# A change to a kernel

A Trainium2 kernel in raw Bass. Each change is traced through the code before it is run; then its result is given, and at the end why.

## The inputs

From the reference program:

~~~python
kernel_name = 'mk_flamingo_gated_d2_seqx_r4_70f2af'
~~~

The reference program's inputs, by name, type and shape:

~~~text
x: float32 [4, 512, 256]
ctx_1024: float32 [4, 64, 256]
mask_1x1xSxS2_ik0: int32 [1, 1, 512, 64]
g_xattn: float32 [2]
g_ffn: float32 [2]
L0_xattn_Wq: float32 [256, 256]
L0_xattn_Wk: float32 [256, 256]
L0_xattn_Wv: float32 [256, 256]
L0_xattn_Wo: float32 [256, 256]
L0_ffn_Wr: float32 [256, 8]
L0_ffn_br: float32 [8]
L0_ffn_W1: float32 [8, 256, 1024]
L0_ffn_b1: float32 [8, 1024]
L0_ffn_W2: float32 [8, 1024, 512]
L0_ffn_b2: float32 [8, 512]
L0_ffn_W3: float32 [8, 512, 256]
L0_ffn_b3: float32 [8, 256]
L1_xattn_Wq_w: float32 [256, 256]
L1_xattn_Wq_b: float32 [256]
L1_xattn_Wk_w: float32 [256, 256]
L1_xattn_Wk_b: float32 [256]
L1_xattn_Wv_w: float32 [256, 256]
L1_xattn_Wv_b: float32 [256]
L1_xattn_Wo_w: float32 [256, 256]
L1_xattn_Wo_b: float32 [256]
L1_ffn_gate_w: float32 [2, 256]
L1_ffn_w1: float32 [2, 256, 1024]
L1_ffn_b1: float32 [2, 1024]
L1_ffn_w2: float32 [2, 1024, 256]
L1_ffn_b2: float32 [2, 256]
L1_ffn_sw1: float32 [256, 1024]
L1_ffn_sb1: float32 [1024]
L1_ffn_sw2: float32 [1024, 256]
L1_ffn_sb2: float32 [256]
~~~

## The kernel

This version passes the check below. Parts that the changes do not touch are left out, as marked.

~~~python
import numpy as np
from contextlib import ExitStack
import concourse.bass as bass
from concourse import mybir
F32 = mybir.dt.float32
F32R = mybir.dt.float32r
BF16 = mybir.dt.bfloat16
I32 = mybir.dt.int32
ALU = mybir.AluOpType
ACT = mybir.ActivationFunctionType
AX = mybir.AxisListType
B, S, D = 4, 512, 256
# ... lines 13 to 15 left out
P = 128
T = B * S
# ... lines 18 to 22 left out
E0, F1, F2 = 8, 1024, 512
E1, FH = 2, 1024
M1, M2, MH = F1 // P, F2 // P, FH // P
SLOT = 256
HALVES = SLOT // P
SLOTS0 = T // SLOT + E0 - 1
# ... lines 29 to 34 left out
BITS = 4
HIDDEN_BANKS = (2, 3, 6, 7)
DRAIN_UNITS = 3
def f32(ap):
    return ap.bitcast(F32)
# ... lines 40 to 88 left out
def sigmoid_attention(nc, k, io):
    QUADS = PAIRS // C
    NORMS = [(0, 0), (1, 0), (2, 0), (3, 0), (0, 1), (1, 1), (2, 1), (3, 1)]
    NTH = {n: i for i, n in enumerate(NORMS)}
# ... lines 93 to 95 left out
    ctx = ExitStack()
    with ctx:
        def sb(name, shape, dt=F32):
            return ctx.enter_context(nc.sbuf_tensor(f"a_{name}", shape, dt))
        def sem(name):
            k["spent"].append(nc.alloc_semaphore(name=f"a_{name}"))
            return k["spent"][-1]
# ... lines 103 to 132 left out
        bn_ok, mv_ok, rs_ok, ln_step = sem("bn_ok"), sem("mv_ok"), sem("rs_ok"), sem("ln_step")
        n1_ok, t1_done, th1_ok, tl1_ok = (sem(n) for n in ("n1_ok", "t1_done", "th1_ok", "tl1_ok"))
# ... lines 135 to 137 left out
        y_done, y_used, lg_done, lg_ok = (sem(n) for n in ("y_done", "y_used", "lg_done", "lg_ok"))
# ... lines 139 to 173 left out
        def _(pool):
# ... lines 175 to 216 left out
            for q in range(1, LAST):
                b, kind = NORMS[q]
# ... lines 219 to 235 left out
        def _(act):
# ... lines 237 to 239 left out
            def q_hi(b):
                act.wait_ge(q_done, b + 1)
                if b >= 2:
                    act.wait_ge(s_done, PAIRS * (b - 1))
                nc.scalar.activation(qT_hi[:, b % 2], ps[:, 2:4, :], ACT.Copy).then_inc(qh_ok, 1)
# ... lines 245 to 285 left out
            def spread(j):
                for a in range(2):
                    r = slice(2 * HD * j, 2 * HD * (j + 1))
                    nc.scalar.activation(kz_hi[r, :, :, j, a, :].rearrange("p c b n -> p (c b) n"),
                                         kT[r].rearrange("p c b n -> p (c b) n"), ACT.Copy, scale=odd[r, a:a + 1]).then_inc(kzh_ok, 1)
# ... lines 291 to 320 left out
        def _(dve):
            def statistics(b, kind):
                q = NTH[b, kind]
                if kind == 0:
                    for i in range(TB):
                        last = nc.vector.bn_stats(ln_st[:, i, :], k["x"][:, b * TB + i, :])
                    last.then_inc(bn_ok, 1)
                dve.wait_ge(bn_ok, 3 * q + 1)
                for i in range(TB):
                    last = nc.vector.bn_aggr(ln_mv[:, q, i, :], ln_st[:, i, :])
                last.then_inc(bn_ok, 1)
                dve.wait_ge(bn_ok, 3 * q + 2)
                nc.vector.tensor_scalar(ln_var[:], ln_mv[:, q, :, 1], EPS, None, ALU.add).then_inc(bn_ok, 1)
                dve.wait_ge(bn_ok, 3 * q + 3)
                nc.vector.tensor_scalar(ln_rstd[:, q].bitcast(I32), ln_var[:].bitcast(I32), -0.5, float(RSQRT_SEED),
                                        ALU.mult, ALU.add).then_inc(mv_ok, 1)
                dve.wait_ge(mv_ok, q + 1)
                if kind or not b:
                    normalise_on_vector(nc, dve, ln_mv[:, q], ln_var[:], last_tmp[:], ln_rstd[:, q], ln_shift[:, q], last_step,
                                        b + kind).then_inc(rs_ok, 1)
            def norm_1(b):
                dve.wait_ge(x_ld[b], 16)
                statistics(b, 0)
# ... lines 344 to 448 left out
        def _(pe):
            def input_T(b):
                if b:
                    pe.wait_ge(n1_ok, b)
                    pe.wait_ge(tl1_ok, b)
                else:
                    pe.wait_ge(n0_ok, 2)
                if b >= 3:
                    pe.wait_ge(th2_ok, b - 2)
                for c in range(C):
                    for i in range(TB):
                        last = nc.tensor.transpose(ps[:, c, i * P:(i + 1) * P], xq[:, i, c * P:(c + 1) * P], k["ident"][:])
                last.then_inc(t1_done, 1)
# ... lines 462 to 493 left out
                        last = nc.tensor.transpose(ps[:, c, i * P:(i + 1) * P], k["xn"][:, b * TB + i, c * P:(c + 1) * P], k["ident"][:])
# ... lines 495 to 551 left out
            for s in range(B + 1):
# ... lines 553 to 563 left out
                if 2 <= s < B:
                    pe.wait_ge(tl1_ok, min(s + 2, B))
# ... lines 566 to 582 left out
def softmax_attention(nc, k, io):
    NORMS = [(0, 0), (1, 0), (2, 0), (3, 0), (0, 1), (1, 1), (2, 1), (3, 1)]
    NTH = {n: i for i, n in enumerate(NORMS)}
# ... lines 586 to 592 left out
    ctx = ExitStack()
    with ctx:
        def sb(name, shape, dt=F32):
            return ctx.enter_context(nc.sbuf_tensor(f"s_{name}", shape, dt))
        def sem(name):
            return ctx.enter_context(nc.semaphore(f"s_{name}"))
# ... lines 599 to 621 left out
        bn_ok, mv_ok, rs_ok, ln_step = sem("bn_ok"), sem("mv_ok"), sem("rs_ok"), sem("ln_step")
        n1_ok, t1_done, th1_ok, tl1_ok = (sem(n) for n in ("n1_ok", "t1_done", "th1_ok", "tl1_ok"))
# ... lines 624 to 628 left out
        y_done, y_used, lg_done, lg_ok = (sem(n) for n in ("y_done", "y_used", "lg_done", "lg_ok"))
        fb_ld, f1_ld, f2_ld = sem("fb_ld"), [sem(f"f1_ld{h}") for h in range(2)], [sem(f"f2_ld{h}") for h in range(2)]
        f1h_ok, f1l_ok, f2h_ok, f2l_ok = (sem(n) for n in ("f1h_ok", "f1l_ok", "f2h_ok", "f2l_ok"))
        u_hb, u_relu, u_hh, u_hl, u_y, u_used = (sem(n) for n in ("u_hb", "u_relu", "u_hh", "u_hl", "u_y", "u_used"))
        WQ, WO = range(2)
        ps = k["ps"]
        kb_ld, ctxh_ok, ctxl_ok, kwh_ok, kwl_ok, kp_done, kT_ok, kzh_ok, kzl_ok, vp_done, vz_ok = (
# ... lines 636 to 641 stand in the diff
        plain = pT[:].rearrange("p j n -> p (j n)")
        kT, kT_hi = (plain[:, a * B * C * KEYS:(a + 1) * B * C * KEYS] for a in range(2))
        kT_lo = oT_lo[:, 0, :]
# ... lines 645 to 652 left out
        block = ctx.enter_context(nc.Block(no_gpsimd_drain=True))
        @block.sync
        def _(sp):
            sp.dma_start(bk[:], io["bk"]).then_inc(kb_ld, 16)
            sp.dma_start(bv[:], io["bv"]).then_inc(kb_ld, 16)
            sp.wait_ge(bo0, 1)
            sp.dma_start(bo[0:1, :], io["bo"]).then_inc(c_ld, 16)
            sp.dma_start(mask_i[:], io["mask"]).then_inc(c_ld, 16)
            sp.dma_start(rw[:], io["rw"][1]).then_inc(c_ld, 16)
            sp.dma_start(bq[:], io["bq"]).then_inc(fb_ld, 16)
            sp.dma_start(k["fb1"][:], io["fb1"]).then_inc(fb_ld, 16)
# ... lines 664 to 670 left out
        def _(pool):
            def gather(b):
                for t in range(b * TB, (b + 1) * TB):
                    pool.indirect_dma_start(out=k["xn"][:, t, :], out_offset=None, in_=k["ys0"],
                                            in_offset=bass.IndirectOffsetOnAxis(ap=k["back0"][:, t:t + 1], axis=0)).then_inc(yg_ok[b], 16)
            def spread(b):
                for c in range(C):
                    last = nc.gpsimd.tensor_tensor(kz_lo[:, b, c].rearrange("p (h n) -> p h n", n=KEYS),
                                                   by_head(f32(kT_lo))[:, b * C + c:b * C + c + 1, :].to_broadcast([P, HPC, KEYS]),
# ... lines 680 to 692 stand in the diff
                if n < NT:
                    pool.wait_ge(mx_ok, n + 1)
                    nc.gpsimd.tensor_tensor(sc[:, n % 3], sc[:, n % 3], top[:, n % 2, :, None].to_broadcast([P, HEADS, KEYS]),
                                            ALU.subtract).then_inc(sub_ok, 1)
# ... lines 697 to 700 left out
                if 1 <= n < B:
                    spread(n)
                if n in W1_AT:
                    h = W1_AT.index(n)
                    pool.wait_ge(f1h_ok, h + 1)
                    nc.gpsimd.tensor_tensor(sw1_lo(h), f32(sw1_lo(h)), f32(sw1_hi(h)), ALU.subtract).then_inc(f1l_ok, 1)
            for h in range(2):
                pool.wait_ge(f2h_ok, h + 1)
                nc.gpsimd.tensor_tensor(sw2_lo(h), f32(sw2_lo(h)), f32(sw2_hi(h)), ALU.subtract).then_inc(f2l_ok, 1)
        @block.scalar
        def _(act):
            def norm(b, kind, out, done):
                q = NTH[b, kind]
                act.wait_ge(rs_ok, q + 1)
# ... lines 715 to 718 left out
            def norm_1(b):
                if b:
                    act.wait_ge(t1_done, b)
                norm(b, 0, xq, n1_ok)
            def transposed_hi(b, done, ok):
                act.wait_ge(done, b + 1)
                nc.scalar.activation(k["xT_hi"][:, :, b * S:(b + 1) * S], ps[:, 0:2, :], ACT.Copy).then_inc(ok, 1)
            def q_hi(b):
                act.wait_ge(q_done, b + 1)
                if b >= 2:
                    act.wait_ge(s_done, TB * (b - 1))
                for m in range(C):
                    last = nc.scalar.activation(qT_hi[:, b % 2, m], ps[:, 2 + m, :], ACT.Identity, bias=bq[:, m:m + 1])
                last.then_inc(qh_ok, 1)
# ... lines 733 to 754 left out
            act.wait_ge(kTh_ok, 1)
            for h in range(HPC):
                nc.scalar.activation(of_head(kz_hi, h), by_head(kT_hi), ACT.Copy, scale=k["head_rows"][:, h:h + 1]).then_inc(kzh_ok, 1)
# ... lines 758 to 769 stand in the diff
                    q_hi(b + 1)
                if r == 3 and 0 <= b - 1 < B:
# ... lines 772 to 787 left out
                if r == 1 and b + 2 < B:
                    norm_1(b + 2)
                if r == 2 and 0 <= b - 2 < B:
                    norm(b - 2, 1, k["xn"][:, (b - 2) * TB:(b - 1) * TB, :], n2_ok)
                if r == 3 and b + 2 < B:
                    transposed_hi(b + 2, t1_done, th1_ok)
# ... lines 794 to 797 left out
                        nc.scalar.activation(sw2_hi(h), f32(sw2_lo(h)), ACT.Copy).then_inc(f2h_ok, 1)
                if n in FIRST:
# ... lines 800 to 806 stand in the diff
                last.then_inc(bn_ok, 1)
                dve.wait_ge(bn_ok, 3 * q + 1)
# ... lines 809 to 814 stand in the diff
                nc.vector.tensor_scalar(ln_rstd[:, q].bitcast(I32), ln_var[:].bitcast(I32), -0.5, float(RSQRT_SEED),
                                        ALU.mult, ALU.add).then_inc(mv_ok, 1)
# ... lines 817 to 823 stand in the diff
                                               in1=xb, op0=ALU.mult, op1=ALU.add).then_inc(xa_ok, 1)
                if b == 0:
# ... lines 826 to 832 stand in the diff
                                        f32(k["xT_hi"][:, :, b * S:(b + 1) * S]), ALU.subtract).then_inc(tl, 1)
            def q_lo(b):
                dve.wait_ge(qh_ok, b + 1)
                for m in range(C):
                    last = nc.vector.scalar_tensor_tensor(out=qT_lo[:, b % 2, m], in0=ps[:, 2 + m, :], scalar=bq[:, m:m + 1],
                                                          in1=f32(qT_hi[:, b % 2, m]), op0=ALU.add, op1=ALU.subtract)
# ... lines 839 to 857 left out
            def residual(b):
                dve.wait_ge(y_done, b + 1)
                xb = k["x"][:, b * TB:(b + 1) * TB, :]
                nc.vector.scalar_tensor_tensor(out=xb, in0=ps[:, 0:2, :].rearrange("p a (t d) -> p (a t) d", d=D), scalar=k["tg"][:, 1:2],
                                               in1=xb, op0=ALU.mult, op1=ALU.add).then_inc(y_used, 1)
                dve.wait_ge(y_used, b + 1)
# ... lines 864 to 867 left out
            def hidden(u):
                if u:
                    dve.wait_ge(u_y, HALVES * u)
                for m in range(MH):
# ... lines 872 to 875 left out
                    nc.vector.tensor_tensor(uh_lo[:, m], u32[:, m % TB, :], f32(uh_hi[:, m]), ALU.subtract).then_inc(u_hl, 1)
            def add_shared(u):
                for t in range(HALVES):
                    dve.wait_ge(u_y, HALVES * u + t + 1)
                    x_tile = k["x"][:, u * HALVES + t, :]
# ... lines 881 to 883 left out
            nc.vector.tensor_tensor(ctx_lo.rearrange("p c b t n -> p (c b) t n"),
                                    k["ctx_raw"][:].rearrange("p c b n -> p (c b) n")[:, :, None, :].to_broadcast([P, C * B, 2, KEYS]),
                                    f32(ctx_hi.rearrange("p c b t n -> p (c b) t n")), ALU.subtract).then_inc(ctxl_ok, 1)
            for w in range(2):
                dve.wait_ge(kwh_ok, w + 1)
                nc.vector.tensor_tensor(kw_lo[:, w], w_raw[:, w], f32(kw_hi[:, w]), ALU.subtract).then_inc(kwl_ok, 1)
            for w in range(2):
                dve.wait_ge(wh_ok, w + 1)
                nc.vector.tensor_tensor(w_lo[:, w], w_raw[:, 2 + w], f32(w_hi[:, w]), ALU.subtract).then_inc(wl_ok, 1)
# ... lines 893 to 897 left out
            nc.vector.tensor_tensor(rw_lo[:], rw[:], f32(rw_hi[:]), ALU.subtract).then_inc(cst_ok, 1)
            nc.vector.tensor_tensor(bo_lo[:], bo[:], f32(bo_hi[:]), ALU.subtract).then_inc(cst_ok, 1)
            nc.vector.tensor_copy(ones_r[:].rearrange("p (a n) -> p a n", a=2), cap[:, 0:1, :].to_broadcast([P, 2, KEYS])).then_inc(cst_ok, 1)
            dve.wait_ge(cst_ok, 6)
# ... lines 902 to 910 stand in the diff
                src = value_rows(b).rearrange("p (j a d) -> p j a d", a=2, d=HD)
                for a in range(2):
                    r = slice(a * KEYS, (a + 1) * KEYS)
# ... lines 914 to 920 stand in the diff
            dve.wait_ge(cap_ok, 2)
            for n in range(TICKS):
                b, r = divmod(n, TB)
                if n < NT:
# ... lines 925 to 938 stand in the diff
                    if b + 2 < B:
                        transposed_lo(b + 2, th1_ok, tl1_ok)
                    if 0 <= b - 1 < B:
                        dve.wait_ge(oh_ok, b)
                        nc.vector.tensor_tensor(oT_lo[:], ps[:, 2:4, :], f32(oT_hi[:]), ALU.subtract).then_inc(ol_ok, 1)
# ... lines 944 to 950 left out
        def _(pe):
            def input_T(b):
                pe.wait_ge(n1_ok, b + 1)
                if b:
                    pe.wait_ge(tl1_ok, b)
                for c in range(C):
                    for i in range(TB):
                        last = nc.tensor.transpose(ps[:, c, i * P:(i + 1) * P], xq[:, i, c * P:(c + 1) * P], k["ident"][:])
                last.then_inc(t1_done, 1)
            def q_proj(b):
                pe.wait_ge(tl1_ok, b + 1)
# ... lines 962 to 1017 left out
                        last = nc.tensor.transpose(ps[:, c, i * P:(i + 1) * P], k["xn"][:, b * TB + i, c * P:(c + 1) * P], k["ident"][:])
# ... lines 1019 to 1042 left out
            def second_layer(u):
                pe.wait_ge(f2l_ok, 2)
                for t in range(HALVES):
                    if u:
                        pe.wait_ge(u_used, HALVES * (u - 1) + t + 1)
# ... lines 1048 to 1059 left out
            for m in range(C):
                for c in range(C):
                    w = slice(m * P, (m + 1) * P)
# ... lines 1063 to 1075 stand in the diff
            pe.wait_ge(cst_ok, 6)
            pe.wait_ge(kzh_ok, HPC)
            scores(0)
            for n in range(TICKS):
# ... lines 1080 to 1091 left out
                if r == 0:
                    if b + 1 < B:
                        q_proj(b + 1)
                    if 0 <= b - 2 < B:
                        pe.wait_ge(tl1_ok, min(b + 2, B))
# ... lines 1097 to 1099 left out
                if r == 1 and 0 <= b - 3 < B:
                    if b == 3:
                        pe.wait_ge(y_used, b - 1)
                    logits(b - 3)
                if r == 2 and b + 2 < B:
                    if b >= 2:
                        pe.wait_ge(y_used, b - 1)
# ... lines 1107 to 1109 left out
                if r == 3 and 0 <= b - 2 < B:
                    pe.wait_ge(tl1_ok, min(b + 3, B))
                    pe.wait_ge(y_used, b - 1)
# ... lines 1113 to 1123 left out
def routing_steps(nc, k, L, sb, sem):
    E = E1 if L else E0
# ... lines 1126 to 1139 left out
    over = sb("over", [P, E, T // SLOT])
    slots = sb("slots", [P, E])
# ... lines 1142 to 1148 left out
        sem(n) for n in ("r_chain", "consts", "oh_ok", "pre_ok", "pos_ok", "scat", "meta_ok"))
# ... lines 1150 to 1152 left out
    def on_pool(pool, meanwhile):
# ... lines 1154 to 1166 left out
        for t in range(NT):
            pool.indirect_dma_start(out=xs, out_offset=bass.IndirectOffsetOnAxis(ap=pos[:, t:t + 1], axis=0),
                                    in_=k["xn"][:, t, :], in_offset=None).then_inc(scat, 16)
# ... lines 1170 to 1174 left out
    def on_dve(dve, between=lambda step: None):
# ... lines 1176 to 1187 left out
        if L:
            link(nc.vector.tensor_reduce(top[:], lg[:], AX.X, ALU.max))
            nc.vector.tensor_tensor(eq[:], lg[:], top[:, :, None].to_broadcast([P, NT, E]), ALU.subtract).then_inc(exp_step, 1)
# ... lines 1191 to 1214 left out
        link(nc.vector.tensor_tensor(tot, tot, slots[:, :, None].to_broadcast([P, E, NT]), ALU.add))
# ... lines 1216 to 1226 left out
def slots_of(nc, eng, meta, e, most):
    word = eng.value_load(meta[0:1, bass.ds(e, 1)], min_val=0, max_val=(((E0 << BITS) + most) << BITS) + most)
    why = "the table is built with these bounds"
    n0 = nc.s_assert_within(eng.snap(word & ((1 << BITS) - 1)), 0, most - 1, skip_runtime_bounds_check_because=why)
    n1 = nc.s_assert_within(eng.snap((word >> BITS) & ((1 << BITS) - 1)), 0, most, skip_runtime_bounds_check_because=why)
    v = nc.s_assert_within(eng.snap(word >> 2 * BITS), 0, E0, skip_runtime_bounds_check_because=why)
    return n0, n1, v
def experts_phase(nc, k, io):
    BL = M1 + M2
    ctx = ExitStack()
    with ctx:
        def sb(name, shape, dt=F32):
            return ctx.enter_context(nc.sbuf_tensor(f"e_{name}", shape, dt))
        def sem(name):
            return ctx.enter_context(nc.semaphore(f"e_{name}"))
        w1_raw, w2_raw, w3_raw = sb("w1_raw", [P, M1, C, P]), sb("w2_raw", [P, M2, M1, P]), sb("w3_raw", [P, M2, D])
        w1_hi, w2_hi, w3_hi = sb("w1_hi", [P, M1, C, P], F32R), sb("w2_hi", [P, M2, M1, P], F32R), sb("w3_hi", [P, M2, D], F32R)
        w1_lo, w2_lo, w3_lo = sb("w1_lo", [P, M1, C, P], F32R), sb("w2_lo", [P, M2, M1, P], F32R), sb("w3_lo", [P, M2, D], F32R)
# ... lines 1245 to 1265 stand in the diff
        ps, meta, xs, ys = k["ps"], k["meta0"], k["xs0"], k["ys0"]
        vz = k["vz"]
        LAST, UNITS = B - 1, T // SLOT
# ... lines 1269 to 1271 left out
        step, over = sb("r_step", [P, UNITS]), sb("r_over", [P, E0, UNITS])
        slots, some, ends, seen, ones, word = (sb(n, [P, w]) for n, w in (
            ("r_slots", E0), ("r_some", E0), ("r_ends", E0 + 1), ("r_prior", E0 + 1), ("r_ones", E0), ("r_word", E0)))
        spare, count = sb("r_spare", [P, E0]), sb("r_count", [P, SLOTS0 + 1])
        past, rowf = sb("r_past", [P, SLOTS0 + 1, E0]), sb("r_rowf", [P, SLOTS0 + 1])
        rows = sb("r_rows", [1, SLOTS0 + 1], I32)
        skip, visit, visit_ok = sb("r_skip", [P, SLOTS0 + 1, E0]), sb("r_visit", [1, SLOTS0 + 1], I32), sem("visit_ok")
        bounds, posy = sb("r_bounds", [P, E0]), sb("r_posy", [P, NT])
        after, gone = sb("r_after", [P, NT, E0]), sb("r_gone", [P, NT])
        consts, r_link, r_oh_ok, r_ranked, r_pos_ok, meta_ok, rows_ok = (
            sem(n) for n in ("consts", "r_link", "r_oh_ok", "r_ranked", "r_pos_ok", "meta_ok", "rows_ok"))
        CONSTS = UNITS + SLOTS0 + 1 + E0 + 4
# ... lines 1284 to 1296 stand in the diff
                        cols = slice(h * M2 // 2, (h + 1) * M2 // 2)
                        sp.dma_start(w2_raw[:, cols], io["W2"][bass.ds(e * P, P), cols]).then_inc(w2_ld[h], 16)
                    sp.wait_ge(w3l_ok, v + 1)
                    sp.dma_start(w3_raw[:], io["W3"][bass.ds(e * P, P)]).then_inc(w3_ld, 16)
                sp.end_ifs()
# ... lines 1302 to 1307 stand in the diff
            sp.wait_ge(fw_st, 16 * 2 * (E1 + 1))
        @block.gpsimd
        def _(pool):
            def bucket_of(s):
                block = pool.value_load(rows[0:1, bass.ds(s, 1)], min_val=0, max_val=E0 * UNITS)
                return xs[bass.ds(block * SLOT, SLOT), :].rearrange("(t p) d -> p t d", p=P)
            def result_of(s):
                return ys[bass.ds((s + 1) * SLOT, SLOT), :].rearrange("(t p) d -> p t d", p=P)
            def slot(s, e=None):
                pool.wait_ge(gt_done, s + 1)
                pool.dma_start(xg[:], bucket_of(s + 1)).then_inc(xg_ld, 16)
# ... lines 1319 to 1325 stand in the diff
            nc.gpsimd.memset(ends[:, 0:1], 0.0).then_inc(consts, 1)
            nc.gpsimd.memset(seen[:, 0:1], 0.0).then_inc(consts, 1)
            nc.gpsimd.memset(meta[:], 0).then_inc(consts, 1)
            for e in range(E0):
                nc.gpsimd.memset(bounds[:, e:e + 1], float((e + 1) * T)).then_inc(consts, 1)
            for j in range(SLOTS0 + 1):
                nc.gpsimd.memset(count[:, j:j + 1], float(j)).then_inc(consts, 1)
            pool.wait_ge(r_pos_ok, 1)
            for t in range(LAST * TB, NT):
                pool.indirect_dma_start(out=xs, out_offset=bass.IndirectOffsetOnAxis(ap=k["pos0"][:, t:t + 1], axis=0),
# ... lines 1336 to 1348 stand in the diff
                with pool.If(n0 < n1):
                    slot(n0, e)
                    with pool.If(n0 + 1 < n1):
                        with pool.Fori(n0 + 1, n1) as s:
                            slot(s)
# ... lines 1354 to 1361 stand in the diff
                for m in range(BL):
                    act.wait_ge(hb_done, s * BL + m + 2)
                    act.wait_ge(hl_ok, s * BL + m + 1)
                    nc.scalar.activation(h32[:, m % RING], ps[:, HIDDEN_BANKS[m % RING], 0:SLOT], ACT.Gelu,
                                         bias=be[:, m:m + 1]).then_inc(gelu_ok, 1)
                    if v is not None and m in W2_AT:
                        i = W2_AT.index(m)
                        if i % 2 == 0:
                            act.wait_ge(w2_ld[i // 2], 16 * v + 16)
                        nc.scalar.activation(w2_hi[:, i], w2_raw[:, i], ACT.Copy).then_inc(w2h_ok, 1)
                    if v is not None and m == W3_AT:
                        act.wait_ge(w3_ld, 16 * v + 16)
                        act.wait_ge(y_done, (s + 1) * HALVES + 1)
                        nc.scalar.activation(w3_hi[:], w3_raw[:], ACT.Copy).then_inc(w3h_ok, 1)
                    if m == M1 - 1:
# ... lines 1377 to 1380 left out
            act.sem_inc(gelu_ok, RING)
# ... lines 1382 to 1384 left out
            def first_weights(v):
                act.wait_ge(w1_ld, 16 * v + 16)
# ... lines 1387 to 1389 left out
            act.wait_ge(zero_ok, 1)
            first_weights(0)
            transposed(0)
            act.wait_ge(meta_ok, 3)
            with act.Fori(0, E0) as e:
# ... lines 1395 to 1401 stand in the diff
                            slot(s)
                    act.end_ifs()
# ... lines 1404 to 1406 left out
        def _(dve):
            def transposed(s):
                dve.wait_ge(gh_ok, s + 1)
                nc.vector.tensor_tensor(gT_lo[:], ps[:, 0, :].rearrange("p (c n) -> p c n", c=C), f32(gT_hi[:]),
                                        ALU.subtract).then_inc(gl_ok, 1)
            def finish(s, loads):
                dve.wait_ge(b3_ld, 16 * loads)
                dve.wait_ge(y_st, 16 * s + 16)
                for t in range(HALVES):
                    dve.wait_ge(y_done, HALVES * s + t + 2)
                    nc.vector.tensor_tensor(yo[:, t], ps[:, 4 + t, 0:D], b3e[:], ALU.add).then_inc(y_used, 1)
            def slot(s, v, first):
                for m in range(BL):
                    n = s * BL + m
                    dve.wait_ge(gelu_ok, n + 1 + RING)
                    nc.vector.tensor_copy(h_hi[:, m], h32[:, m % RING]).then_inc(hh_ok, 1)
                    dve.wait_ge(hh_ok, n + 1)
# ... lines 1424 to 1439 stand in the diff
                nonlocal links
                links += 1
                ins.then_inc(r_link, 1)
# ... lines 1443 to 1451 left out
            link(nc.vector.tensor_reduce(slots[:], over[:], AX.X, ALU.add))
            link(nc.vector.tensor_scalar(some[:], slots[:], 0.0, None, ALU.is_gt))
            link(nc.vector.tensor_tensor_scan(ends[:, 1:E0 + 1], ones[:], slots[:], 0.0, ALU.mult, ALU.add))
# ... lines 1455 to 1462 left out
            link(nc.vector.tensor_scalar(spare[:], slots[:], -1.0, float(UNITS), ALU.mult, ALU.add))
            link(nc.vector.tensor_tensor(past[:], count[:, :, None].to_broadcast([P, SLOTS0 + 1, E0]),
                                         ends[:, None, 1:E0 + 1].to_broadcast([P, SLOTS0 + 1, E0]), ALU.is_ge))
            link(nc.vector.tensor_tensor(skip[:], past[:], spare[:, None, :].to_broadcast([P, SLOTS0 + 1, E0]), ALU.mult))
# ... lines 1467 to 1469 left out
            link(nc.vector.tensor_tensor(past[:], past[:], some[:, None, :].to_broadcast([P, SLOTS0 + 1, E0]), ALU.mult))
# ... lines 1471 to 1480 left out
            def first_weights(v):
                dve.wait_ge(w1_ld, 16 * v + 16)
                nc.vector.tensor_copy(w1_hi[:, 0:Q1], w1_raw[:, 0:Q1]).then_inc(w1q_ok, 1)
                for h in range(W1Q):
                    if h:
                        dve.wait_ge(w1h_ok, (W1Q - 1) * v + h)
                    else:
# ... lines 1488 to 1508 stand in the diff
        def _(pe):
            def transpose_slot(s):
                pe.wait_ge(xg_ld, 16 * s + 16)
                for c in range(C):
                    for t in range(HALVES):
# ... lines 1514 to 1516 left out
            def slot(s, v):
                pe.wait_ge(gl_ok, s + 1)
                for m in range(M1):
                    if m % Q1 == 0:
                        pe.wait_ge(w1l_ok, W1Q * v + m // Q1 + 2)
                    pe.wait_ge(gelu_ok, s * BL + m + 1)
                    for c in range(C):
                        last = mm3(nc, ps[:, HIDDEN_BANKS[m % RING], 0:SLOT], w1_hi[:, m, c], w1_lo[:, m, c], gT_hi[:, c], gT_lo[:, c], c == 0, c == C - 1)
                    last.then_inc(hb_done, 1)
                transpose_slot(s + 1)
                for m in range(M2):
                    pe.wait_ge(gelu_ok, s * BL + M1 + m + 1)
                    out = ps[:, HIDDEN_BANKS[m % RING], 0:SLOT]
                    if m == 0:
                        pe.wait_ge(w2h_ok, v * M2 + 1)
                        for j in range(M1):
                            pe.wait_ge(hl_ok, s * BL + j + 1 + RING)
                            nc.tensor.matmul(out, w2_hi[:, m, j], h_hi[:, j], start=j == 0, stop=False)
                            nc.tensor.matmul(out, w2_hi[:, m, j], h_lo[:, j], start=False, stop=False)
                    pe.wait_ge(w2l_ok, (v + 1) * M2 + m + 1)
                    for j in range(M1):
# ... lines 1538 to 1542 left out
                pe.wait_ge(w3l_ok, v + 2)
                pe.wait_ge(y_used, HALVES * s + 2)
                for j in range(M2):
                    pe.wait_ge(hl_ok, s * BL + M1 + j + 1 + RING)
# ... lines 1547 to 1551 left out
            pe.sem_inc(hb_done, 1)
            pe.sem_inc(y_done, HALVES + 1)
# ... lines 1554 to 1566 left out
def last_ffn_phase(nc, k, io, out):
# ... lines 1568 to 1570 left out
    ctx = ExitStack()
    with ctx:
        def sb(name, shape, dt=F32):
            return ctx.enter_context(nc.sbuf_tensor(f"f_{name}", shape, dt))
        def sem(name):
            return ctx.enter_context(nc.semaphore(f"f_{name}"))
# ... lines 1577 to 1581 left out
        xn = k["xn"][:].rearrange("p t d -> p (t d)")
        xg = xn[:, 12 * D:14 * D].rearrange("p (t d) -> p t d", t=HALVES)
        yo = xn[:, 14 * D:16 * D].rearrange("p (t d) -> p t d", t=HALVES)
        r1_hi, r1_lo = sb("w1_hi", [P, E1, C, FH], F32R), sb("w1_lo", [P, E1, C, FH], F32R)
        r2_hi, r2_lo = (sb(n, [P, 2, FH], F32R) for n in ("w2_hi", "w2_lo"))
# ... lines 1587 to 1601 left out
        RING = len(HIDDEN_BANKS)
# ... lines 1603 to 1605 left out
        b_ld, wh_ok, wl_ok, xg_ld, y_st, got, x_ok, o_st = (
            sem(n) for n in ("b_ld", "wh_ok", "wl_ok", "xg_ld", "y_st", "got", "x_ok", "o_st"))
# ... lines 1608 to 1610 left out
        relu_ok, hh_ok, hl_ok, y_done, y_used = (sem(n) for n in ("relu_ok", "hh_ok", "hl_ok", "y_done", "y_used"))
        ps, meta, xs, ys = k["ps"], k["meta1"], k["xs1"], k["ys1"]
        HALF = [(f, which, h) for f, which in ((0, 1), (1, 1), (0, 0), (1, 0)) for h in range(2)]
        route = routing_steps(nc, k, 1, sb, sem)
        block = ctx.enter_context(nc.Block(no_gpsimd_drain=True))
# ... lines 1616 to 1619 left out
        def _(sp):
            for n, (f, which, h) in enumerate(HALF):
# ... lines 1622 to 1624 left out
                if n == 1:
                    sp.dma_start(b2[:].rearrange("p f d -> p (f d)"), io["fb2"]).then_inc(b_ld, 16)
# ... lines 1627 to 1631 left out
        def _(pool):
            def slot(s):
                pool.wait_ge(gt_done, s + 1)
                pool.dma_start(xg, xs[bass.ds((s + 1) * SLOT, SLOT), :].rearrange("(t p) d -> p t d", p=P)).then_inc(xg_ld, 16)
                pool.wait_ge(y_used, HALVES * (s + PB) + HALVES + 2)
                pool.dma_start(ys[bass.ds(s * SLOT, SLOT), :].rearrange("(t p) d -> p t d", p=P), yo).then_inc(y_st, 16)
            route.pool(pool, lambda: nc.gpsimd.memset(tick[:], 0.0).then_inc(tick_ok, 1))
            pool.dma_start(ys[SLOTS1 * SLOT:(SLOTS1 + 1) * SLOT, :].rearrange("(t p) d -> p t d", p=P), yg[:, 0:HALVES, :]).then_inc(y_st, 16)
            pool.dma_start(xg, xs[0:SLOT, :].rearrange("(t p) d -> p t d", p=P)).then_inc(xg_ld, 16)
            pool.wait_ge(route.meta_ok, 2)
            for e in range(E1):
                n0, n1, _ = slots_of(nc, pool, meta, e, SLOTS1)
# ... lines 1644 to 1658 left out
        def _(act):
# ... lines 1660 to 1679 left out
            for e in range(E1):
                n0, n1, _ = slots_of(nc, act, meta, e, SLOTS1)
# ... lines 1682 to 1689 left out
        def _(dve):
# ... lines 1691 to 1703 left out
            def hidden(q, between=lambda m: None):
                for m in range(MH):
# ... lines 1706 to 1709 left out
                    nc.vector.tensor_tensor(h_lo[:, m], h32[:, m % RING], f32(h_hi[:, m]), ALU.subtract).then_inc(hl_ok, 1)
                    between(m)
            def constant_hidden(e):
                rb_w = rb[:, e * MH:(e + 1) * MH, None].to_broadcast([P, MH, P])
                link(nc.vector.tensor_copy(rb_hi[:], rb_w))
                nc.vector.tensor_tensor(rb_lo[:], rb_w, f32(rb_hi[:]), ALU.subtract).then_inc(rb_ok, 1)
            def add_shared(q, t, x_tile):
                dve.wait_ge(y_done, HALVES * q + t + 1)
                nc.vector.scalar_tensor_tensor(out=x_tile, in0=ps[:, 4 + t, 0:D], scalar=k["tg"][:, 3:4], in1=x_tile,
                                               op0=ALU.mult, op1=ALU.add).then_inc(y_used, 1)
# ... lines 1720 to 1722 left out
            dve.sem_inc(hl_ok, RING)
            dve.sem_inc(y_used, 2)
            route.dve(dve)
            for u in range(PB):
                hidden(u, lambda m: weights_lo(u * MH // 2 + m // 2) if m % 2 else None)
                if u == PB - 1:
                    dve.wait_ge(b_ld, 16)
# ... lines 1730 to 1743 left out
            for e in range(E1):
                n0, n1, _ = slots_of(nc, dve, meta, e, SLOTS1)
                with dve.If(n0 < n1):
                    with dve.Fori(n0, n1) as s:
                        hidden(s + PB)
                        transposed(s + 1)
                        dve.wait_ge(y_st, 16 * s + 16)
                        for t in range(HALVES):
                            dve.wait_ge(y_done, HALVES * (s + PB) + t + 1)
                            nc.vector.tensor_tensor(yo[:, t], ps[:, 4 + t, 0:D], row[:, e], ALU.add).then_inc(y_used, 1)
                dve.end_ifs()
            for u in range(DONE + PB, UNITS):
                hidden(u - DONE + n1)
                if u >= UNITS - 2:
                    dve.wait_ge(y_used, (u - DONE + n1) * HALVES + 2)
# ... lines 1759 to 1765 left out
            dve.wait_ge(y_used, (UNITS - DONE + n1) * HALVES + 2)
            dve.sem_inc(x_ok, 1)
        @block.tensor
        def _(pe):
            def transpose_slot(s):
                pe.wait_ge(xg_ld, 16 * s + 16)
# ... lines 1772 to 1776 left out
            def unit(q, f, xh, xl, between=lambda: None):
# ... lines 1778 to 1784 left out
                for t in range(HALVES):
                    pe.wait_ge(y_used, HALVES * q + t + 1)
                    r = slice(t * P, (t + 1) * P)
                    for j in range(MH):
                        if t == 0:
                            pe.wait_ge(hl_ok, q * MH + j + 1 + RING)
# ... lines 1791 to 1809 left out
            for e in range(E1):
                n0, n1, _ = slots_of(nc, pe, meta, e, SLOTS1)
                with pe.If(n0 < n1):
                    with pe.Fori(n0, n1) as s:
# ... lines 1814 to 1816 left out
            with pe.Fori(DONE + PB, UNITS) as u:
                shared(u + n1 - DONE, u)
def build(nc, io, out):
    ctx = ExitStack()
    with ctx:
        def sb(name, shape, dt=F32):
            return ctx.enter_context(nc.sbuf_tensor(name, shape, dt))
        k = {
            "ps": ctx.enter_context(nc.psum_tensor("psum", [P, 8, 512], F32)),
            "x": sb("x_res", [P, NT, D]),
            "xn": sb("x_norm", [P, NT, D]),
# ... lines 1828 to 1835 left out
            "meta0": sb("meta0", [1, E0 + 2], I32), "meta1": sb("meta1", [1, E1 + 1], I32),
        }
        k["spent"] = []
        table = k["lg1"][:].rearrange("p t e -> p (t e)")
# ... lines 1840 to 1846 stand in the diff
            k[n] = nc.dram_tensor(n, (rows, D), F32, kind="Internal").ap()
        with ExitStack() as inner:
            def isb(name, shape, dt=F32):
                return inner.enter_context(nc.sbuf_tensor(name, shape, dt))
            k["zeros"] = isb("zeros", [P, 1024 // P * D])
            k["xT_hi"], k["xT_lo"] = isb("xT_hi_0", [P, C, T], F32R), isb("xT_lo_0", [P, C, T], F32R)
            sigmoid_attention(nc, k, io)
        k["kz_hi"], k["kz_lo"] = (sb(n, [P, B, C, HPC * KEYS], F32R) for n in ("kz_hi", "kz_lo"))
        k["vz"] = sb("vz", [P, B, PAIRS, 2 * HD])
        experts_phase(nc, k, io)
# ... lines 1857 to 1862 left out
        softmax_attention(nc, k, io)
        last_ffn_phase(nc, k, io, out)
def kernel(**inputs):
# ... lines 1866 to 1903 left out
    io = dict(ap)
# ... lines 1905 to 1907 left out
        io[n] = ap[n].to_broadcast([P, ap[n].shape[1]])
    build(nc, io, out.rearrange(rows, b=B, p=P))
    r = run_bass_kernel_spmd(nc, [{f"in_{n}": v for n, v in arrays.items()}], core_ids=[0])
    return r.results[0]["out_0"].reshape(B, S, D)
~~~

## The check

Each version is built for the chip and then run in the instruction-level simulator with its race detector on. The run must end, and the outputs must be finite and agree with the reference within bounds. A version can fail by a data race, a semaphore race, a deadlock, NaN or inf, wrong values, a read of memory that it has not written, or a refusal by the build. The simulator fills memory that was never written with NaN and refuses most reads of bytes that still belong to an earlier tile.

## Change 1, to the kernel above

~~~diff
--- before.py
+++ after.py
@@ -636,6 +636,7 @@
             sem(n) for n in ("kb_ld", "ctxh_ok", "ctxl_ok", "kwh_ok", "kwl_ok", "kp_done", "kT_ok", "kzh_ok", "kzl_ok",
                              "vp_done", "vz_ok"))
         kTh_ok, kTl_ok = sem("kTh_ok"), sem("kTl_ok")
+        gate, gate_ok = sb("gate", [P, 2]), sem("gate_ok")
         bk, bv = sb("bk", [P, C]), sb("bv", [P, D])
         ctx_hi, ctx_lo = (k[n][:, 0, T // 2:].rearrange("p (c b t n) -> p c b t n", c=C, b=B, t=2) for n in ("xT_hi", "xT_lo"))
         kw_hi, kw_lo = (k[n][:, 1, T // 2:].rearrange("p (w c d) -> p w c d", w=2, c=C) for n in ("xT_hi", "xT_lo"))
@@ -680,13 +681,20 @@
                                                    k["head_rows"][:, :, None].to_broadcast([P, HPC, KEYS]), ALU.mult)
                 last.then_inc(kzl_ok, 1)
             nc.gpsimd.memset(bo[:], 0.0).then_inc(bo0, 1)
+            nc.gpsimd.memset(gate[:], 0.0).then_inc(gate_ok, 1)
+            pool.wait_ge(gate_ok, 1)
+            slots = pool.value_load(k["meta0"][0:1, E0 + 1:E0 + 2], min_val=1, max_val=SLOTS0)
+            pool.wait_ge(k["y0_st"], slots * 16 + 32)
+            nc.gpsimd.tensor_tensor(gate[:, 1:2], gate[:, 0:1], gate[:, 0:1], ALU.add).then_inc(gate_ok, 1)
+            pool.wait_ge(gate_ok, 2)
             gather(0)
             pool.wait_ge(yg_ok[0], 16 * TB)
             gather(1)
+            pool.wait_ge(rs_ok, 1)
+            pool.wait_ge(kTl_ok, 1)
+            spread(0)
             pool.wait_ge(yg_ok[1], 16 * TB)
             gather(2)
-            pool.wait_ge(tl1_ok, 1)
-            spread(0)
             pool.wait_ge(yg_ok[2], 16 * TB)
             gather(3)
             for n in range(NT + 1):
@@ -758,12 +766,12 @@
             norm_1(0)
             transposed_hi(0, t1_done, th1_ok)
             norm_1(1)
+            act.wait_ge(fb_ld, 32)
+            q_hi(0)
+            transposed_hi(1, t1_done, th1_ok)
             for h in range(2):
                 act.wait_ge(f1_ld[h], 16)
                 nc.scalar.activation(sw1_hi(h), f32(sw1_lo(h)), ACT.Copy).then_inc(f1h_ok, 1)
-            act.wait_ge(fb_ld, 32)
-            q_hi(0)
-            transposed_hi(1, t1_done, th1_ok)
             for n in range(TICKS):
                 b, r = divmod(n, TB)
                 if r == 1 and b + 1 < B:
@@ -800,7 +808,7 @@
                     hidden(FIRST[n])
         @block.vector
         def _(dve):
-            def statistics(b, kind):
+            def sums(b, kind):
                 q = NTH[b, kind]
                 for i in range(TB):
                     last = nc.vector.bn_stats(ln_st[:, i, :], k["x"][:, b * TB + i, :])
@@ -809,6 +817,8 @@
                 for i in range(TB):
                     last = nc.vector.bn_aggr(ln_mv[:, q, i, :], ln_st[:, i, :])
                 last.then_inc(bn_ok, 1)
+            def norm_chain(b, kind):
+                q = NTH[b, kind]
                 dve.wait_ge(bn_ok, 3 * q + 2)
                 nc.vector.tensor_scalar(ln_var[:], ln_mv[:, q, :, 1], EPS, None, ALU.add).then_inc(bn_ok, 1)
                 dve.wait_ge(bn_ok, 3 * q + 3)
@@ -817,7 +827,7 @@
                 dve.wait_ge(mv_ok, q + 1)
                 normalise_on_vector(nc, dve, ln_mv[:, q], ln_var[:], ln_tmp[:], ln_rstd[:, q], ln_shift[:, q], ln_step, q).then_inc(rs_ok, 1)
                 dve.wait_ge(rs_ok, q + 1)
-            def norm_1(b):
+            def add_rows(b):
                 dve.wait_ge(yg_ok[b], 16 * TB)
                 xb = k["x"][:, b * TB:(b + 1) * TB, :]
                 nc.vector.scalar_tensor_tensor(out=xb, in0=k["xn"][:, b * TB:(b + 1) * TB, :], scalar=k["tg"][:, 2:3],
@@ -826,7 +836,7 @@
                     dve.wait_ge(kTh_ok, 1)
                     nc.vector.tensor_tensor(kT_lo, kT, kT_hi, ALU.subtract).then_inc(kTl_ok, 1)
                 dve.wait_ge(xa_ok, b + 1)
-                statistics(b, 0)
+                sums(b, 0)
             def transposed_lo(b, th, tl):
                 dve.wait_ge(th, b + 1)
                 nc.vector.tensor_tensor(k["xT_lo"][:, :, b * S:(b + 1) * S], ps[:, 0:2, :],
@@ -902,9 +912,11 @@
             nc.vector.tensor_scalar(cap[:], mask_i[:], 0.0, HUGE - MASKED, ALU.not_equal, ALU.mult).then_inc(cap_ok, 1)
             dve.wait_ge(cap_ok, 1)
             nc.vector.tensor_scalar(cap[:], cap[:], MASKED, None, ALU.add).then_inc(cap_ok, 1)
-            norm_1(0)
-            norm_1(1)
+            add_rows(0)
+            norm_chain(0, 0)
+            add_rows(1)
             transposed_lo(0, th1_ok, tl1_ok)
+            norm_chain(1, 0)
             dve.wait_ge(kb_ld, 32)
             dve.wait_ge(vp_done, B)
             for b in range(B):
@@ -914,7 +926,6 @@
                     last = nc.vector.tensor_tensor(vz[r, b, :, a * HD:(a + 1) * HD], src[r, :, a, :],
                                                    bv[r, :].rearrange("p (j a d) -> p j a d", a=2, d=HD)[:, :, a, :], ALU.add)
                 last.then_inc(vz_ok, 1)
-            norm_1(2)
             dve.wait_ge(fb_ld, 32)
             q_lo(0)
             transposed_lo(1, th1_ok, tl1_ok)
@@ -925,14 +936,17 @@
                     bounded(n)
                 if 1 <= n < NT + 1:
                     reciprocals(n - 1)
-                if r == 0 and 1 <= b < B - 2:
-                    norm_1(b + 2)
+                if r == 0 and b + 2 < B:
+                    add_rows(b + 2)
+                if r == 1 and b + 2 < B:
+                    norm_chain(b + 2, 0)
                 if r == 1:
                     if b + 1 < B:
                         q_lo(b + 1)
                     if 0 <= b - 2 < B:
                         residual(b - 2)
-                        statistics(b - 2, 1)
+                        sums(b - 2, 1)
+                        norm_chain(b - 2, 1)
                 if r == 2 and 0 <= b - 3 < B:
                     logits(b - 3)
                 if r == 3:
@@ -1063,13 +1077,13 @@
                     last = mm3(nc, ps[:, 2 + m, 0:B * KEYS], kw_hi[:, 0, c, w], kw_lo[:, 0, c, w],
                                ctx_hi[:, c, :, 0, :], ctx_lo[:, c, :, 0, :], c == 0, c == C - 1)
             last.then_inc(kp_done, 1)
+            input_T(0)
             pe.wait_ge(kwl_ok, 2)
             for b in range(B):
                 for c in range(C):
                     last = mm3(nc, value_rows(b), ctx_hi[:, c, b].rearrange("p t n -> p (t n)"),
                                ctx_lo[:, c, b].rearrange("p t n -> p (t n)"), kw_hi[:, 1, c, :], kw_lo[:, 1, c, :], c == 0, c == C - 1)
                 last.then_inc(vp_done, 1)
-            input_T(0)
             pe.wait_ge(kT_ok, 1)
             q_proj(0)
             input_T(1)
@@ -1245,21 +1259,23 @@
         W1Q = 4
         Q1 = M1 // W1Q
         W2_AT = (5,M1-1,M1,M1+1)
+        W2_LOW_AT = {M1 - 1: (0, 1), M1: (2,), M1 + 1: (3,)}
         W3_AT = M1 + 2
         FINISH_AT = M1+1
         RING = len(HIDDEN_BANKS)
         w2_ld = [sem(f"w2_ld{h}") for h in range(2)]
-        b12, b3e = sb("b12", [P, E0 * BL]), sb("b3e", [P, D])
+        b3e = sb("b3e", [P, D])
         b3_ld, zero_ok, w1q_ok, fw_st = sem("b3_ld"), sem("zero_ok"), sem("w1q_ok"), sem("fw_st")
         warm = sb("warm", [P, 2])
-        be = sb("be", [P, BL])
+        be, be_next = sb("be", [P, BL]), sb("be_next", [P, BL])
         be_ok = sem("be_ok")
         xg = sb("xg", [P, HALVES, D])
         gT_hi, gT_lo = sb("gT_hi", [P, C, SLOT], F32R), sb("gT_lo", [P, C, SLOT], F32R)
         h32 = sb("h32", [P, RING, SLOT])
         h_hi, h_lo = sb("h_hi", [P, BL, SLOT], F32R), sb("h_lo", [P, BL, SLOT], F32R)
-        yo = sb("yo", [P, HALVES, D])
-        b_ld, w1_ld, w3_ld, xg_ld, y_st = (sem(n) for n in ("b_ld", "w1_ld", "w3_ld", "xg_ld", "y_st"))
+        yo = k["xn"][:, 0:HALVES]
+        b_ld, w1_ld, w3_ld, xg_ld = (sem(n) for n in ("b_ld", "w1_ld", "w3_ld", "xg_ld"))
+        y_st = k["y0_st"]
         w1h_ok, w1l_ok, w2h_ok, w2l_ok, w3h_ok, w3l_ok = (sem(n) for n in ("w1h_ok", "w1l_ok", "w2h_ok", "w2l_ok", "w3h_ok", "w3l_ok"))
         gt_done, gh_ok, gl_ok, hb_done = (sem(n) for n in ("gt_done", "gh_ok", "gl_ok", "hb_done"))
         gelu_ok, hh_ok, hl_ok, y_done, y_used = (sem(n) for n in ("gelu_ok", "hh_ok", "hl_ok", "y_done", "y_used"))
@@ -1284,13 +1300,14 @@
         block = ctx.enter_context(nc.Block(no_gpsimd_drain=True))
         @block.sync
         def _(sp):
-            sp.dma_start(b12[:], io["b12"]).then_inc(b_ld, 16)
             sp.wait_ge(meta_ok, 3)
             with sp.Fori(0, E0) as e:
                 n0, n1, v = slots_of(nc, sp, meta, e, SLOTS0)
                 with sp.If(n0 < n1):
                     sp.wait_ge(w1l_ok, v * W1Q + 1)
                     sp.dma_start(w1_raw[:], io["W1"][bass.ds(e * P, P)]).then_inc(w1_ld, 16)
+                    sp.wait_ge(be_ok, v + 1)
+                    sp.dma_start(be_next[:], io["b12"][:, bass.ds(e * BL, BL)]).then_inc(b_ld, 16)
                     sp.wait_ge(xg_ld, 16)
                     for h in range(2):
                         sp.wait_ge(w2l_ok, v * M2 + (h + 1) * M2 // 2)
@@ -1302,6 +1319,8 @@
             visits = sp.value_load(meta[0:1, E0:E0 + 1], min_val=1, max_val=E0)
             sp.wait_ge(w1l_ok, visits * W1Q + 1)
             sp.dma_start(w1_raw[:], io["W1"][0:P]).then_inc(w1_ld, 16)
+            sp.wait_ge(be_ok, visits + 1)
+            sp.dma_start(be_next[:], io["b12"][:, 0:BL]).then_inc(b_ld, 16)
             for which in range(2):
                 for f in range(E1 + 1):
                     sp.dma_start(k["fw"][which, f], io["fw"][which, f]).then_inc(fw_st, 16)
@@ -1319,7 +1338,7 @@
                 pool.wait_ge(y_used, HALVES * s + HALVES)
                 if e is not None:
                     pool.dma_start(b3e[:], io["b3"][:, bass.ds(e * D, D)]).then_inc(b3_ld, 16)
-                pool.dma_start(result_of(s - 1), yo[:]).then_inc(y_st, 16)
+                pool.dma_start(result_of(s - 1), yo).then_inc(y_st, 16)
             for j in range(UNITS):
                 nc.gpsimd.memset(step[:, j:j + 1], float(j * SLOT)).then_inc(consts, 1)
             nc.gpsimd.memset(ones[:], 1.0).then_inc(consts, 1)
@@ -1336,13 +1355,13 @@
                                         in_=k["xn"][:, t, :], in_offset=None).then_inc(k["scat0"], 16)
             nc.clear_and_free_semaphores(k["spent"])
             nc.gpsimd.memset(warm[:], 0.0).then_inc(zero_ok, 1)
-            nc.gpsimd.memset(yo[:], 0.0).then_inc(zero_ok, 1)
             pool.dma_start(b3e[:], io["b3"][:, 0:D]).then_inc(b3_ld, 16)
-            pool.wait_ge(zero_ok, 2)
-            pool.dma_start(ys[0:SLOT, :].rearrange("(t p) d -> p t d", p=P), yo[:]).then_inc(y_st, 16)
             pool.wait_ge(rows_ok, 1)
             pool.wait_ge(k["scat0"], 16 * NT)
             pool.dma_start(xg[:], bucket_of(0)).then_inc(xg_ld, 16)
+            nc.gpsimd.memset(yo, 0.0).then_inc(zero_ok, 1)
+            pool.wait_ge(zero_ok, 2)
+            pool.dma_start(ys[0:SLOT, :].rearrange("(t p) d -> p t d", p=P), yo).then_inc(y_st, 16)
             pool.wait_ge(meta_ok, 3)
             with pool.Fori(0, E0) as e:
                 n0, n1, v = slots_of(nc, pool, meta, e, SLOTS0)
@@ -1354,8 +1373,7 @@
                     pool.end_ifs()
                 pool.end_ifs()
             pool.wait_ge(y_used, HALVES * n1 + HALVES)
-            pool.dma_start(result_of(n1 - 1), yo[:]).then_inc(y_st, 16)
-            pool.wait_ge(y_st, n1 * 16 + 32)
+            pool.dma_start(result_of(n1 - 1), yo).then_inc(y_st, 16)
         @block.scalar
         def _(act):
             def slot(s, v=None):
@@ -1395,7 +1413,7 @@
                 n0, n1, v = slots_of(nc, act, meta, e, SLOTS0)
                 with act.If(n0 < n1):
                     nc.scalar.activation(warm[:, 1:2], warm[:, 0:1], ACT.Gelu)
-                    act.wait_ge(be_ok, v + 1)
+                    act.wait_ge(be_ok, v + 2)
                     slot(n0, v)
                     with act.If(n0 + 1 < n1):
                         with act.Fori(n0 + 1, n1) as s:
@@ -1424,16 +1442,16 @@
                     nc.vector.tensor_tensor(h_lo[:, m], h32[:, m % RING], f32(h_hi[:, m]), ALU.subtract).then_inc(hl_ok, 1)
                     if m == FINISH_AT and not first:
                         finish(s, v + 2)
-                    if first and m in W2_AT:
-                        i = W2_AT.index(m)
-                        dve.wait_ge(w2h_ok, v * M2 + i + 1)
-                        nc.vector.tensor_tensor(w2_lo[:, i], w2_raw[:, i], f32(w2_hi[:, i]), ALU.subtract).then_inc(w2l_ok, 1)
+                    if first:
+                        for i in W2_LOW_AT.get(m, ()):
+                            dve.wait_ge(w2h_ok, v * M2 + i + 1)
+                            nc.vector.tensor_tensor(w2_lo[:, i], w2_raw[:, i], f32(w2_hi[:, i]), ALU.subtract).then_inc(w2l_ok, 1)
                     if first and m == W3_AT:
                         dve.wait_ge(w3h_ok, v + 1)
                         nc.vector.tensor_tensor(w3_lo[:], w3_raw[:], f32(w3_hi[:]), ALU.subtract).then_inc(w3l_ok, 1)
                     if m == M1 - 1:
                         transposed(s + 1)
-            for start, by in ((hl_ok, RING), (w1l_ok, 1), (w2l_ok, M2), (w3l_ok, 1)):
+            for start, by in ((hl_ok, RING), (w1l_ok, 1), (w2l_ok, M2), (w3l_ok, 1), (be_ok, 1)):
                 dve.sem_inc(start, by)
             links = 0
             def link(ins):
@@ -1488,21 +1506,24 @@
                         dve.wait_ge(w1q_ok, v + 1)
                     w = slice(h * Q1, (h + 1) * Q1)
                     nc.vector.tensor_tensor(w1_lo[:, w], w1_raw[:, w], f32(w1_hi[:, w]), ALU.subtract).then_inc(w1l_ok, 1)
+            def biases(v):
+                dve.wait_ge(b_ld, 16 * v + 16)
+                nc.vector.tensor_copy(be[:], be_next[:]).then_inc(be_ok, 1)
             first_weights(0)
             transposed(0)
-            finish(0, 1)
-            dve.wait_ge(b_ld, 16)
+            dve.sem_inc(y_used, HALVES)
+            biases(0)
             with dve.Fori(0, E0) as e:
                 n0, n1, v = slots_of(nc, dve, meta, e, SLOTS0)
                 with dve.If(n0 < n1):
-                    dve.wait_ge(gelu_ok, n0 * BL + RING)
-                    nc.vector.tensor_copy(be[:], b12[:, bass.ds(e * BL, BL)]).then_inc(be_ok, 1)
                     slot(n0, v, True)
                     with dve.If(n0 + 1 < n1):
                         with dve.Fori(n0 + 1, n1) as s:
                             slot(s, v, False)
                     dve.end_ifs()
                     first_weights(v + 1)
+                    dve.wait_ge(gelu_ok, n1 * BL + RING)
+                    biases(v + 1)
                     finish(n1, v + 2)
                 dve.end_ifs()
         @block.tensor
@@ -1840,7 +1861,7 @@
         k["r_rank"] = table[:, 0:E0]
         k["r_seen"], k["r_base"] = (table[:, a:a + E0 // 2].bitcast(BF16) for a in (E0, 2 * E0))
         k["back0"] = k["pos1"]
-        k["scat0"] = ctx.enter_context(nc.semaphore("scat0"))
+        k["scat0"], k["y0_st"] = (ctx.enter_context(nc.semaphore(n)) for n in ("scat0", "y0_st"))
         k["wa_ld"], k["ctx_ld"] = (ctx.enter_context(nc.semaphore(n)) for n in ("wa_ld", "ctx_ld"))
         k["fw"] = nc.dram_tensor("fw", (2, E1 + 1, P, 2 * FH), F32, kind="Internal").ap()
         for n, rows in (("xs0", E0 * T + SLOT), ("ys0", (SLOTS0 + 2) * SLOT), ("xs1", (SLOTS1 + 1) * SLOT), ("ys1", (SLOTS1 + 1) * SLOT)):
~~~

### Trace

1. Hunks in order.
   - softmax: adds `gate` [P,2] and `gate_ok`.
   - softmax pool: loads `meta0[E0+1]`, waits on `y0_st`, moves `spread(0)` behind `rs_ok` and `kTl_ok`.
   - softmax act: `q_hi(0)` and `transposed_hi(1)` move ahead of `sw1_hi`.
   - softmax dve: `statistics` splits into `sums` and `norm_chain`, `norm_1` becomes `add_rows`, and the loop places change.
   - softmax pe: `input_T(0)` moves before the value products.
   - experts: `W2_LOW_AT`; `b12` replaced by `be_next`; `yo` aliases `xn[:, 0:2]`; `y_st` is the outer `y0_st`.
   - experts sp: loads `be_next` per visit. Pool: the zero store moves and the last `y_st` wait goes. Act: `be_ok` threshold is v + 2.
   - experts dve: `finish(0, 1)` becomes `dve.sem_inc(y_used, HALVES)`; `biases` is added.
   - build: adds semaphore `y0_st`.

2. `gate`: the memset raises `gate_ok` to 1, it is waited, then the add reads column 0 and writes column 1, and 2 is waited. Both operands are SBUF, legal on GpSimd. The store count is one zero store, one store in each of n slots, and one final: 16n + 32. The gate waits `slots * 16 + 32`, which is exact if `meta0[E0+1]` holds n. That word's writer is in left-out lines; the tensor already has E0+2 words and `meta_ok` is awaited at 3.

3. Could `gather(0)` overwrite `yo` while the final store reads it? The gate demands every store's full count before the gather is issued, so `xn` and `ys0` are both safe.

4. `spread(0)` reads `kT_lo`. It waits `kTl_ok` 1, raised by the DVE subtraction itself in `add_rows(0)`. `yg_ok[0]` is served before the pool reaches that wait, so there is no cycle.

5. Normalisation counts. (0,0): `sums` gives `bn_ok` 1 and 2, the chain gives 3. (1,0): 4, 5, 6. (2,0) has sums at n=0 and chain at n=1; (3,0) at n=4 and n=5; (0,1) follows at n=9 with 13, 14, 15. The order matches NORMS. Each chain waits `rs_ok` before `ln_var` is reused.

6. Prologue cycle? DVE `norm_chain(0,0)` gives `rs_ok` 1, act gives `n1_ok` 1, PE `input_T(0)` gives `t1_done` 1, act gives `th1_ok` 1, DVE gives `tl1_ok` 1, then `norm_chain(1,0)` runs. PE passes the value products on `kwl_ok`, which DVE issued earlier. Act `q_hi(0)` needs `fb_ld` 32 (two loads) and `q_proj(0)`, neither of which needs `f1h_ok`. Act `norm_1(2)` at n=1 meets DVE's chain at n=1; act's order inside that tick is partly left out.

7. Value banks: the old code already ran `input_T(0)` and `q_proj(0)` before DVE reached the `vz` reads, so value rows were outside banks 0 to 3. The moved transposes write banks 0 and 1 only.

8. Biases. `be_ok` starts at 1. sp visit 0 waits 1 and loads; `biases(0)` waits `b_ld` 16, and `be_ok` becomes 2; act waits 2. sp visit 1 waits 2. After visit 0 DVE waits `gelu_ok` n1·BL + 4, with all of that visit's GELUs done, then copies. Last: sp waits visits+1, loads, and DVE waits 16·visits+16. Closed.

9. `W2_LOW_AT`: M1 = 8, so lows are made at m=7 (0 and 1), 8 and 9, while act makes highs at 5, 7, 8, 9. Act issues high 1 after GELU 7, which DVE has already consumed by then. Every wait is fed, and four `w2l_ok` increments remain.

10. `yo` as `xn[:, 0:2]`: the memset comes after `scat0` reaches 16·NT, so all scatter reads of `xn` have finished. Shape [P,2,256] matches the old tile.

11. `finish(0, 1)` carried four waits: `b3_ld` 16, `y_st` 16, and `y_done` 2 and 3. Its `y_used` increments came after these. Now `dve.sem_inc(y_used, HALVES)` raises 2 with none of them. PE may write banks 4 and 5 at once, which is harmless because nothing reads them earlier.

12. What does the pool's slot(0, e) now have behind it? It waits `gt_done` 1 and then `y_used` 2, and issues `pool.dma_start(b3e[:], io["b3"][:, bass.ds(e * D, D)])`. Earlier the pool issued `pool.dma_start(b3e[:], io["b3"][:, 0:D])` with `b3_ld`. No pool wait between names `b3_ld`: they are `rows_ok`, `scat0`, `zero_ok`, `meta_ok`, `gt_done`, `y_used`. The waited engines do not wait on it either in the printed lines. Two DMAs write `b3e` without an awaited completion between them.

13. Does the shared queue order them? The Trainium skill's DMA page says that two DMAs on one engine or queue are not ordered by it, and that the completion semaphore is the ordering available. It also says the increment is a strongly ordered write, so `xg_ld` reaching 16 (behind `gt_done`) would imply on silicon that earlier SWDGE writes on those engines landed. That covers the first `b3e` load physically, yet it is not a wait on that load's own semaphore. For a first expert e > 0 the two loads hold different bytes, and `finish` at `b3_ld` 32 fixes only the sum.

14. The same gap on DRAM: the zero store writes `ys[0:SLOT]` and is now issued after the `xg` load, so `xg_ld` does not cover it. slot(0) stores `result_of(-1)`, which is `ys[(−1+1)·SLOT : SLOT]`, the same rows. Formerly `finish(0, 1)` waited `y_st` 16 between them. Now `y_used` 2 comes from the bare increment, so both stores can be in flight. Both carry zeros, so values would not differ, but two writes to the same memory stand unordered.

15. Later trips: finish(1) waits `y_st` 32, both stores complete, and `b3_ld` at the full total. The chain from slot 1 on is as before; only the first slot is open.

16. Forecast: no hang, count error or illegal operand follows from the printed lines. The unordered pairs of writes to `b3e` and to `ys0` rows 0 to 255 exist on every run, since slot 0 always occurs. A race detector that orders DMAs only by awaited semaphores reports them first; the remaining doubt is whether one pool queue counts as ordered.

Verdict before the run: it fails with a data race (chance of passing: 42 in 100).

### Result

The version failed with a data race.

~~~text
RaceCondition: Single-core race (core 0)
WRITE(ys0) without proper synchronization with prior op WRITE(ys0) that updates y0_st to 16, but this WRITE only waited on y0_st >= 0. Both are SDMA packets (numbered per (queue, engine) ring, over the whole run, in the order their producers registered them): prior is packets on SWDGE queue 0 (qPoolDynamic) engines 0,1,2,3,4,5,6,7,8,9,10,11,12,13,14,15 (#18 on engine 0); current is packets on SWDGE queue 0 (qPoolDynamic) engines 0,1,2,3,4,5,6,7,8,9,10,11,12,13,14,15 (#21 on engine 0): same ring (engine 0), but no packet from #18 up to (not including) #21 carries DMB or WB, and a bit on the lat [cut]
Prior Instruction I-1640 :  PL DMACopy wait:S[e_zero_ok]>=2 out=[dt.float32@ys0_set:[[256, 128], [32768, 2], [1, 256]]] in=[dt.float32@x_norm_set:[[4096, 128], [256, 2], [1, 256]]] queue=qPoolDynamic mode=Copy oob_is_err=True cce_op=AluOpType.bypass single_packet=False ant_dge_precooked=False  update:S[y0_st]+=16
Current Instruction I-1707 :  PL DMACopy out=[dt.float32@ys0_set:R[Pool_tmp_1705][[256, 128], [32768, 2], [1, 256]], R64[Pool_bcreg1_lo:Pool_bcreg1_hi]] in=[dt.float32@x_norm_set:[[4096, 128], [256, 2], [1, 256]], R64[Pool_bcreg1_lo:Pool_bcreg1_hi]] queue=qPoolDynamic mode=Copy oob_is_err=True cce_op=AluOpType.bypass single_packet=False ant_dge_precooked=False  update:S[y0_st]+=16
~~~

## Trying a fix

Step 14 found it: I-1640 is the zero store raising `y0_st` to 16, I-1707 is slot 0's `result_of(-1)` store, which waited on 0. The message is cut. The pool issues both stores, so it must wait there; `b3_ld` 16 likewise closes step 12's `b3e` pair.

~~~diff
--- before.py
+++ after.py
@@ -1363,4 +1363,6 @@
             pool.wait_ge(zero_ok, 2)
             pool.dma_start(ys[0:SLOT, :].rearrange("(t p) d -> p t d", p=P), yo).then_inc(y_st, 16)
+            pool.wait_ge(b3_ld, 16)
+            pool.wait_ge(y_st, 16)
             pool.wait_ge(meta_ok, 3)
             with pool.Fori(0, E0) as e:
~~~

Both first transfers are complete before the pool enters the expert loop, so slot 0's load and store follow them. Each wait is fed by a transfer already issued, so no cycle arises, and every later increment of `b3_ld` and `y0_st` is issued after the wait. Totals stay unchanged. The remaining risk is a second fault in the softmax phase, where the gate rests on `meta0[E0+1]` and where the tick order is partly left out. Chance of passing: 80 in 100.

The patched version passed the check.

The run confirms the cure: the zero store now completes before slot 0's store (simulator only, not run on a chip). It gives up overlap of both transfers with the pool's later work. The two waits were not tested apart. "likewise closes step 12's `b3e` pair" is false: `xg_ld` 16 behind `gt_done` 1 already ordered that pair, though the line that raises `gt_done` is left out. "so it must wait there" is too strict: waiting `y_st` 16 on DVE before `dve.sem_inc(y_used, HALVES)` would also order the two stores; that was not run.

## Why change 1 failed

The deciding rule is that of the Trainium skill's DMA page: one queue does not order a later DMA's write after an earlier DMA's write, and an awaited completion semaphore does. Before the change, `finish(0, 1)` waited `y_st` 16 on DVE before raising the `y_used` 2 that the pool awaits.

In the failing version both stores send the zeros of `yo`: `finish(1)` waits `y_st` 32 before `yo` changes. The code therefore indicates unharmed values on a chip.

The trace in hindsight. The trace's forecast was right. Step 14 decided it, building on step 11.

Step 16 is false in "The unordered pairs of writes to `b3e`": `xg_ld` 16, reached before `gt_done` 1, covers the earlier load, as step 13 itself says. Slot 0's `b3e` load is issued before the store that failed, and the run did not report it. Step 12's "without an awaited completion between them" is false for the same reason: PE awaits the completion `xg_ld` 16 between the two loads.

Step 9, "which DVE has already consumed by then", is false: no wait says so; DVE's low part waits `w2h_ok` instead.

Step 7, "already ran `input_T(0)` and `q_proj(0)`", is false for `q_proj(0)`: no printed wait puts it before the `vz` reads.

Step 2 rested on left-out lines for the word in `meta0`; the patched version passed with that gate unchanged. The failing run settles the doubt whether one pool queue orders writes: it does not.

To carry over. When a wait-bearing call such as `finish(0, 1)` is replaced by a bare semaphore increment, list each wait it carried and find what now orders the accesses that this wait kept apart, such as two DMA writes to the same rows, even if both write the same values.
